# A change to a kernel

A Trainium2 kernel in Tile for eight cores. Each change is traced through the code before it is run; then its result is given, and at the end why.

## The inputs

From the reference program:

~~~python
kernel_name = 'mk_xattn_seq_d2_seqx_r4_294ca2'
~~~

The reference program's inputs, by name, type and shape, before any split over the cores:

~~~text
x: bfloat16 [16, 112, 320]
ctx_768: bfloat16 [16, 375, 192]
L0_xattn_Wq: bfloat16 [320, 320]
L0_xattn_Wk: bfloat16 [192, 320]
L0_xattn_Wv: bfloat16 [192, 320]
L0_xattn_Wq_ca: bfloat16 [4, 320]
L0_xattn_Wk_ca: bfloat16 [192, 320]
L0_xattn_Wv_ca: bfloat16 [192, 320]
L0_xattn_Wout: bfloat16 [320, 320]
L0_xattn_b_out: bfloat16 [320]
L1_xattn_Wq: bfloat16 [320, 320]
L1_xattn_Wk: bfloat16 [192, 320]
L1_xattn_Wv: bfloat16 [192, 320]
L1_xattn_Wo: bfloat16 [320, 320]
L1_xattn_bo: bfloat16 [320]
~~~

## The kernel

This version passes the check below.

~~~python
import concourse.bass as bass
from concourse import mybir
BF = mybir.dt.bfloat16
F32 = mybir.dt.float32
ALU = mybir.AluOpType
ACT = mybir.ActivationFunctionType
X = mybir.AxisListType.X
S = 112
KT = 107
H0, D0 = 8, 40
H1, D1 = 20, 16
def windows(ap, step, n, width):
    return bass.AP(tensor=ap.tensor, offset=ap.offset, ap=[ap.ap[0], (step, n), (1, width)])
def input_shard_spec():
    sh = (("core_a", "core_b", "hbm"), None, None)
    return {"x": sh, "ctx_768": sh}
def kernel(tc, ins, outs):
    nc = tc.nc
    x, ctx = ins["x"], ins["ctx_768"]
    sc0, sc1 = D0 ** -0.5, D1 ** -0.5
    PE, DVE, POOL, SC = nc.tensor, nc.vector, nc.gpsimd, nc.scalar
    with (
        tc.tile_pool(name="const", bufs=1) as cp,
        tc.tile_pool(name="work", bufs=2) as wp,
        tc.tile_pool(name="probs", bufs=6) as pp,
        tc.psum_pool(name="ps_s", bufs=2) as ps_s,
        tc.psum_pool(name="ps_u", bufs=1) as ps_u,
        tc.psum_pool(name="ps_m", bufs=3) as ps_m,
    ):
        ctx_sb = [cp.tile([125, 3, 192], BF, name=f"ctx{b}") for b in range(2)]
        x_sb = cp.tile([116, 2, 321], BF, name="x_sb")
        wk0 = cp.tile([96, 2, 344], BF, name="wk0")
        wv0 = cp.tile([96, 2, 320], BF, name="wv0")
        wk1 = cp.tile([96, 2, 384], BF, name="wk1")
        wv1 = cp.tile([96, 2, 320], BF, name="wv1")
        wca = cp.tile([96, 2, 2, 321], BF, name="wca")
        wq0 = cp.tile([KT, 3, 344], BF, name="wq0")
        wq1 = cp.tile([KT, 3, 384], BF, name="wq1")
        wo0 = cp.tile([KT, 3, 321], BF, name="wo0")
        wo1 = cp.tile([KT, 3, 320], BF, name="wo1")
        def ld96(eng, dst, name):
            eng.dma_start(out=dst, in_=ins[name][:, :].rearrange("(t p) n -> p t n", p=96))
        def ld107(eng, dst, name, bias=None):
            w = ins[name]
            eng.dma_start(out=dst[:, 0:2, 0:320], in_=w[0:214, :].rearrange("(t p) n -> p t n", p=KT))
            eng.dma_start(out=dst[0:106, 2, 0:320], in_=w[214:320, :])
            eng.dma_start(out=dst[106:107, 2, 0:320], in_=(bias if bias is not None else ins["L0_xattn_b_out"])[:].rearrange("(o n) -> o n", o=1))
        POOL.memset(x_sb[:, :, 320:321], 0.0)
        POOL.memset(wk0[:, :, 320:344], 0.0)
        POOL.memset(wq0[:, :, 320:344], 0.0)
        POOL.memset(wk1[:, :, 320:384], 0.0)
        POOL.memset(wq1[:, :, 320:384], 0.0)
        POOL.memset(wca[:, :, :, 320:321], 0.0)
        POOL.memset(wo0[:, :, 320:321], 0.0)
        for b in range(2):
            nc.sync.dma_start(out=ctx_sb[b][:], in_=ctx[b].rearrange("(p c) n -> p c n", c=3))
            if b == 0:
                nc.scalar.dma_start(out=x_sb[0:112, :, 0:320], in_=x[:, :, :].rearrange("b q n -> q b n"))
                nc.scalar.dma_start(out=x_sb[112:116, 0, 0:320], in_=ins["L0_xattn_Wq_ca"][:, :])
                nc.scalar.dma_start(out=x_sb[112:116, 1, 0:320], in_=ins["L0_xattn_Wq_ca"][:, :])
                ld96(nc.sync, wk0[:, :, 0:320], "L0_xattn_Wk")
                ld107(nc.scalar, wq0, "L0_xattn_Wq")
        ld96(nc.sync, wv0[:], "L0_xattn_Wv")
        ld96(nc.sync, wca[:, 0, :, 0:320], "L0_xattn_Wk_ca")
        ld96(nc.sync, wca[:, 1, :, 0:320], "L0_xattn_Wv_ca")
        ld107(nc.sync, wo0, "L0_xattn_Wout", ins["L0_xattn_b_out"])
        ld96(nc.sync, wk1[:, :, 0:320], "L1_xattn_Wk")
        ld96(nc.sync, wv1[:], "L1_xattn_Wv")
        ld107(nc.sync, wq1, "L1_xattn_Wq")
        ld107(nc.sync, wo1, "L1_xattn_Wo", ins["L1_xattn_bo"])
        ones = cp.tile([128, 896], BF, name="ones")
        ident = cp.tile([128, 128], BF, name="ident")
        sel = cp.tile([96, 2, 112], BF, name="sel")
        hm = cp.tile([KT, 3, 8], BF, name="hm")
        m32 = cp.tile([32, 8, 112], BF, name="m32")
        par = cp.tile([128, 2], F32, name="par")
        POOL.memset(ones[:], 1.0)
        def keep(out, in_, pattern, base, cm, op=ALU.is_ge):
            POOL.affine_select(out=out, in_=in_, compare_op=op, fill=0.0, base=base, pattern=pattern, channel_multiplier=cm)
        keep(ident[:], ones[:, 0:128], [[-1, 128]], 0, 1, ALU.is_equal)
        o224 = ones[0:96, 0:224].rearrange("p (t j) -> p t j", t=2)
        keep(sel[:], o224, [[-111 * 96, 2], [191, 112]], 0, -111)
        keep(sel[:], sel[:], [[111 * 96, 2], [-191, 112]], 110, 111)
        o24 = ones[0:KT, 0:24].rearrange("p (t j) -> p t j", t=3)
        keep(hm[:], o24, [[KT, 3], [-40, 8]], 0, 1)
        keep(hm[:], hm[:], [[-KT, 3], [40, 8]], 39, -1)
        o896 = ones[0:32, :].rearrange("p (t j) -> p t j", t=8)
        keep(m32[:], o896, [[-4, 8], [0, 112]], 0, 1)
        keep(m32[:], m32[:], [[4, 8], [0, 112]], 3, -1)
        g8 = cp.tile([128, 8], BF, name="g8")
        keep(g8[:], ones[:, 0:8], [[-16, 8]], 0, 1)
        keep(g8[:], g8[:], [[16, 8]], 15, -1)
        gv = g8[:].rearrange("p (s u) -> p u s", u=2)
        DVE.reduce_sum(par[:], gv, axis=X)
        vaug0 = [cp.tile([125, 3, H0, D0 + 1], BF, name=f"va0{b}") for b in range(2)]
        vaug1 = [cp.tile([125, 3, H1, D1 + 1], BF, name=f"va1{b}") for b in range(2)]
        xaug = cp.tile([112, 2, H0, D0 + 1], BF, name="xaug")
        for b in range(2):
            POOL.memset(vaug0[b][:, :, :, D0:], 1.0)
            POOL.memset(vaug1[b][:, :, :, D1:], 1.0)
        POOL.memset(xaug[:, :, :, D0:], 1.0)
        for b in range(2):
            POOL.tensor_copy(xaug[:, b, :, 0:D0], x_sb[0:112, b, 0:320].rearrange("p (h d) -> p h d", h=H0))
        ctxT = [cp.tile([96, 2, 3, 125], BF, name=f"ctxT{b}") for b in range(2)]
        caT = cp.tile([96, 2, 2, 4], BF, name="caT")
        xT = cp.tile([KT, 3, 228], BF, name="xT")
        def ctx_T(b, eng):
            pt = ps_m.tile([96, 2, 3, 126], BF, tag="m", name="pt")
            for t in range(2):
                for c in range(3):
                    PE.transpose(pt[:, t, c, 0:125], ctx_sb[b][:, c, 96 * t:96 * t + 96], ident[0:125, 0:125])
            if eng == 0:
                SC.copy(ctxT[b][:], pt[:, :, :, 0:125])
            else:
                DVE.tensor_copy(ctxT[b][:], pt[:, :, :, 0:125])
            POOL.tensor_copy(caT[:, :, b, 0:1], ctxT[b][:, :, 2, 123:124])
            POOL.tensor_copy(caT[:, :, b, 1:4], ctxT[b][:, :, :, 124])
        def x_T():
            pt = ps_m.tile([KT, 3, 228], BF, tag="m", name="ptx")
            for t in range(3):
                PE.transpose(pt[:, t, 0:116], x_sb[:, 0, KT * t:KT * t + KT], ident[0:116, 0:116])
                PE.transpose(pt[:, t, 116:228], x_sb[0:112, 1, KT * t:KT * t + KT], ident[0:112, 0:112])
            DVE.tensor_copy(xT[:], pt[:])
        def xTb(b, t):
            return xT[:, t, 0:112] if b == 0 else xT[:, t, 116:228]
        kT0 = [cp.tile([128, 4, 375], BF, name=f"kT0{b}") for b in range(2)]
        kT1 = [cp.tile([128, 3, 375], BF, name=f"kT1{b}") for b in range(2)]
        qT0 = cp.tile([128, 4, 224], BF, name="qT0")
        def evac(i, out, in_):
            if i == 0:
                SC.copy(out, in_)
            else:
                DVE.tensor_copy(out, in_)
        def k_proj0(b, t, e):
            pk = ps_m.tile([128, 375], F32, tag="m", name="pk")
            for k in range(2):
                for u in range(2):
                    h = 2 * t + u
                    PE.matmul(pk[64 * u:64 * u + 64, :], wk0[:, k, 40 * h:40 * h + 64],
                              ctxT[b][:, k].rearrange("p c n -> p (c n)"), start=(k == 0), stop=(k == 1))
            evac(e, kT0[b][:, t, :], pk[:])
        def q_proj0(t, e):
            pq = ps_m.tile([128, 224], F32, tag="m", name="pq")
            for k in range(3):
                n = 107 if k < 2 else 106
                for u in range(2):
                    h = 2 * t + u
                    PE.matmul(pq[64 * u:64 * u + 64, :].rearrange("p (b q) -> p b q", b=2), wq0[0:n, k, 40 * h:40 * h + 64],
                              windows(xT[0:n, k, 0:228], 116, 2, 112), start=(k == 0), stop=(k == 2))
            evac(e, qT0[:, t, :], pq[:])
        def v_proj(b, c, w, dst, nh, d, e):
            pv = ps_m.tile([125, 320], F32, tag="m", name="pv")
            for k in range(2):
                PE.matmul(pv[:], ctxT[b][:, k, c, :], w[:, k, :], start=(k == 0), stop=(k == 1))
            evac(e, dst[b][:, c, :, 0:d], pv[:].rearrange("p (h d) -> p h d", h=nh))
        def k_proj1(b, t, e):
            pk = ps_m.tile([128, 375], F32, tag="m", name="pk1")
            for k in range(2):
                PE.matmul(pk[:], wk1[:, k, 128 * t:128 * t + 128],
                          ctxT[b][:, k].rearrange("p c n -> p (c n)"), start=(k == 0), stop=(k == 1))
            evac(e, kT1[b][:, t, :], pk[:])
        gT = cp.tile([32, 224], BF, name="gT")
        blk = [cp.tile([32, 8, 112], BF, name=f"blk{b}") for b in range(2)]
        kblk = cp.tile([KT, 2, 3, 8, 4], BF, name="kblk")
        vblk = cp.tile([KT, 2, 3, 8, 4], BF, name="vblk")
        w2 = cp.tile([32, 2, 321], BF, name="w2")
        POOL.memset(w2[:, :, 320:321], 0.0)
        def g_proj():
            wb = cp.tile([KT, 3, 8, 4], BF, name="wb")
            POOL.tensor_mul(wb[:], xT[:, :, 112:116].unsqueeze(2).to_broadcast([KT, 3, 8, 4]),
                            hm[:].unsqueeze(3).to_broadcast([KT, 3, 8, 4]))
            pg = ps_m.tile([32, 2, 112], F32, tag="m", name="pg")
            for b in range(2):
                for k in range(3):
                    n = 107 if k < 2 else 106
                    PE.matmul(pg[:, b, :], wb[0:n, k].rearrange("p h t -> p (h t)"), xTb(b, k)[0:n], start=(k == 0), stop=(k == 2))
            DVE.tensor_copy(gT[:], pg[:].rearrange("p b q -> p (b q)"))
        def ca_blk(b):
            carep = wp.tile([96, 2, 8, 4], BF, name="carep")
            POOL.tensor_copy(carep[:], caT[:, :, b, :].unsqueeze(2).to_broadcast([96, 2, 8, 4]))
            pr = ps_m.tile([32, 112], F32, tag="m", name="pr")
            for k in range(2):
                PE.matmul(pr[:], carep[:, k].rearrange("p h t -> p (h t)"), sel[:, k, :], start=(k == 0), stop=(k == 1))
            rep = wp.tile([32, 112], BF, name="rep")
            DVE.tensor_copy(rep[:], pr[:])
            POOL.tensor_mul(blk[b][:], rep[:].unsqueeze(1).to_broadcast([32, 8, 112]), m32[:])
        def ca_kv():
            pc = ps_m.tile([KT, 2, 3, 8], F32, tag="m", name="pc")
            for kv in range(2):
                for m in range(3):
                    for k in range(2):
                        PE.matmul(pc[:, kv, m, :], wca[:, kv, k, KT * m:KT * m + KT],
                                  caT[:, k].rearrange("p b t -> p (b t)"), start=(k == 0), stop=(k == 1))
            cc = cp.tile([KT, 2, 3, 8], BF, name="cc")
            DVE.tensor_copy(cc[:], pc[:])
            for kv, dst in ((0, kblk), (1, vblk)):
                for b in range(2):
                    POOL.tensor_mul(dst[:, b], cc[:, kv, :, 4 * b:4 * b + 4].unsqueeze(2).to_broadcast([KT, 3, 8, 4]),
                                    hm[:].unsqueeze(3).to_broadcast([KT, 3, 8, 4]))
        def w2_proj(b):
            pw = ps_m.tile([32, 320], F32, tag="m", name="pw")
            for k in range(3):
                n = 107 if k < 2 else 106
                PE.matmul(pw[:], vblk[0:n, b, k].rearrange("p h t -> p (h t)"), wo0[0:n, k, 0:320], start=(k == 0), stop=(k == 2))
            DVE.tensor_copy(w2[:, b, 0:320], pw[:])
        def normalise(pu, nh, d, name, bias):
            r = wp.tile([112, nh], F32, name=f"r{name}")
            DVE.reciprocal(r[:], pu[:, :, d])
            o = wp.tile([112, 321], BF, name=f"o{name}")
            DVE.tensor_mul(o[:, 0:320].rearrange("p (h d) -> p h d", h=nh), pu[:, :, 0:d], r[:].unsqueeze(2).to_broadcast([112, nh, d]))
            POOL.memset(o[:, 320:321], bias)
            pt = ps_m.tile([KT, 3, 112], BF, tag="m", name="pto")
            for t in range(3):
                PE.transpose(pt[:, t, :], o[:, KT * t:KT * t + KT], ident[0:112, 0:112])
            oT = wp.tile([KT, 3, 112], BF, name=f"oT{name}")
            DVE.tensor_copy(oT[:], pt[:])
            return oT
        def attn0(b):
            pu = ps_u.tile([112, H0, D0 + 1], F32, tag="u", name="pu0")
            for t in range(4):
                s = ps_s.tile([128, 2, 512], F32, tag="s", name="s")
                for c in range(3):
                    for u in range(2):
                        PE.matmul(s[0:125, u, 112 * c:112 * c + 112], kT0[b][64 * u:64 * u + 40, t, 125 * c:125 * c + 125],
                                  qT0[64 * u:64 * u + 40, t, 112 * b:112 * b + 112], start=True, stop=True)
                p = pp.tile([125, 2, 336], BF, tag="p", name="p")
                SC.activation(p[:], s[0:125, :, 0:336], ACT.Exp, scale=sc0)
                for u in range(2):
                    for c in range(3):
                        n = 124 if c < 2 else 123
                        PE.matmul(pu[:, 2 * t + u, :], p[0:n, u, 112 * c:112 * c + 112], vaug0[b][0:n, c, 2 * t + u, :], start=(c == 0), stop=(c == 2))
            return normalise(pu, H0, D0, "h", 1.0)
        def attn_ca(b):
            s = ps_s.tile([128, 2, 512], F32, tag="s", name="sca")
            for u in range(2):
                PE.matmul(s[0:112, u, 0:448], gT[:, 112 * b:112 * b + 112], blk[b][:, 4 * u:4 * u + 4].rearrange("p h q -> p (h q)"), start=True, stop=True)
            p = wp.tile([112, 2, 448], BF, name="pca")
            SC.activation(p[:], s[0:112, :, 0:448], ACT.Exp, scale=sc0)
            pu = ps_u.tile([112, H0, D0 + 1], F32, tag="u", name="puc")
            for h in range(8):
                PE.matmul(pu[:, h, :], p[:, h // 4, 112 * (h % 4):112 * (h % 4) + 112], xaug[:, b, h, :], start=True, stop=True)
            cT = normalise(pu, H0, D0, "c", 0.0)
            pq = ps_m.tile([KT, 3, 112], F32, tag="m", name="pq2")
            for m in range(3):
                for k in range(3):
                    n = 107 if k < 2 else 106
                    PE.matmul(pq[:, m, :], wq0[0:n, k, KT * m:KT * m + KT], cT[0:n, k, :], start=(k == 0), stop=(k == 2))
            q2 = wp.tile([KT, 3, 112], BF, name="q2")
            DVE.tensor_copy(q2[:], pq[:])
            p2 = ps_m.tile([112, 32], F32, tag="m", name="ps2")
            for k in range(3):
                n = 107 if k < 2 else 106
                PE.matmul(p2[:], q2[0:n, k, :], kblk[0:n, b, k].rearrange("p h t -> p (h t)"), start=(k == 0), stop=(k == 2))
            mx = wp.tile([112, 8], F32, name="mx")
            p2v = p2[:].rearrange("p (h t) -> p h t", h=8)
            DVE.reduce_max(mx[:], p2v, axis=X)
            e2 = wp.tile([112, 8, 4], F32, name="e2")
            DVE.tensor_sub(e2[:], p2v, mx[:].unsqueeze(2).to_broadcast([112, 8, 4]))
            SC.activation(e2[:], e2[:], ACT.Exp, scale=sc0)
            sm = wp.tile([112, 8], F32, name="sm")
            DVE.reduce_sum(sm[:], e2[:], axis=X)
            DVE.reciprocal(sm[:], sm[:])
            n2 = wp.tile([112, 8, 4], BF, name="n2")
            DVE.tensor_mul(n2[:], e2[:], sm[:].unsqueeze(2).to_broadcast([112, 8, 4]))
            pt = ps_m.tile([32, 112], BF, tag="m", name="pt2")
            PE.transpose(pt[:], n2[:].rearrange("p h t -> p (h t)"), ident[0:112, 0:112])
            pT = wp.tile([32, 112], BF, name="pT2")
            DVE.tensor_copy(pT[:], pt[:])
            return pT
        x1 = cp.tile([112, 2, 320], BF, name="x1")
        qm = [cp.tile([128, 2, 3, 112], BF, name=f"qm{b}") for b in range(2)]
        def mid(b, hT, pT):
            p1 = ps_m.tile([KT, 3, 112], F32, tag="m", name="p1T")
            for m in range(3):
                for k in range(3):
                    PE.matmul(p1[:, m, :], wo0[:, k, KT * m:KT * m + KT], hT[:, k, :], start=(k == 0), stop=False)
                PE.matmul(p1[:, m, :], w2[:, b, KT * m:KT * m + KT], pT[:], start=False, stop=True)
            x1T = wp.tile([KT, 3, 112], BF, name="x1T")
            DVE.tensor_add(x1T[:], p1[:], xT[:, :, 0:112] if b == 0 else xT[:, :, 116:228])
            pq = ps_m.tile([128, 3, 112], F32, tag="m", name="pq1")
            for m in range(3):
                for k in range(3):
                    n = 107 if k < 2 else 106
                    PE.matmul(pq[:, m, :], wq1[0:n, k, 128 * m:128 * m + 128], x1T[0:n, k, :], start=(k == 0), stop=(k == 2))
            for u in range(2):
                DVE.tensor_scalar_mul(qm[b][:, u], pq[:], par[:, u:u + 1])
            p1n = ps_m.tile([112, 320], F32, tag="m", name="p1n")
            for k in range(3):
                PE.matmul(p1n[:], hT[:, k, :], wo0[:, k, 0:320], start=(k == 0), stop=False)
            PE.matmul(p1n[:], pT[:], w2[:, b, 0:320], start=False, stop=True)
            DVE.tensor_add(x1[:, b, :], p1n[:], x_sb[0:112, b, 0:320])
        y = [cp.tile([112, 320], BF, name=f"y{b}") for b in range(2)]
        ev = [cp.tile([112, 8, 320], BF, name=f"ev{b}") for b in range(2)]
        def attn1(b):
            pu = ps_u.tile([112, H1, D1 + 1], F32, tag="u", name="pu1")
            for sp in range(5):
                for u in range(2):
                    s = ps_s.tile([128, 2, 512], F32, tag="s", name="s1")
                    for c in range(3):
                        for j in range(2):
                            sl = 2 * sp + j
                            r, t = 32 * (sl % 4), sl // 4
                            PE.matmul(s[0:125, j, 112 * c:112 * c + 112], kT1[b][r:r + 32, t, 125 * c:125 * c + 125],
                                      qm[b][r:r + 32, u, t, :], start=True, stop=True)
                    p = pp.tile([125, 2, 336], BF, tag="p", name="p1")
                    SC.activation(p[:], s[0:125, :, 0:336], ACT.Exp, scale=sc1)
                    for j in range(2):
                        h = 2 * (2 * sp + j) + u
                        for c in range(3):
                            PE.matmul(pu[:, h, :], p[:, j, 112 * c:112 * c + 112], vaug1[b][:, c, h, :], start=(c == 0), stop=(c == 2))
            oT = normalise(pu, H1, D1, "o", 1.0)
            py = ps_m.tile([112, 320], F32, tag="m", name="py")
            for k in range(3):
                PE.matmul(py[:], oT[:, k, :], wo1[:, k, :], start=(k == 0), stop=(k == 2))
            DVE.tensor_add(y[b][:], py[:], x1[:, b, :])
        def send(b):
            with tc.collective(replica_groups=[list(range(8))], shared_outs=[ev[b][:]], sems=1) as cc:
                (recv,) = cc.sems
                cc.remote_dma_broadcast_einops(ev[b][:], y[b][:], remote_sem=recv, repeat="R p f -> S p R f")
                cc.wait_inc(recv, 16, acquire=[ev[b][:]])
            nc.sync.dma_start(out=outs[0][:, :, :].rearrange("(r b) q f -> b q r f", b=2)[b], in_=ev[b][:])
        ctx_T(0, 0)
        x_T()
        for t in range(4):
            k_proj0(0, t, t % 2)
            q_proj0(t, (t + 1) % 2)
        g_proj()
        ca_blk(0)
        for c in range(3):
            v_proj(0, c, wv0, vaug0, H0, D0, c % 2)
        ctx_T(1, 1)
        hT0 = attn0(0)
        ca_kv()
        w2_proj(0)
        pT0 = attn_ca(0)
        for t in range(4):
            k_proj0(1, t, 1)
        for c in range(3):
            v_proj(1, c, wv0, vaug0, H0, D0, 1)
        for t in range(3):
            k_proj1(0, t, 1)
        ca_blk(1)
        w2_proj(1)
        mid(0, hT0, pT0)
        hT1 = attn0(1)
        pT1 = attn_ca(1)
        for c in range(3):
            v_proj(0, c, wv1, vaug1, H1, D1, 1)
        attn1(0)
        mid(1, hT1, pT1)
        for t in range(3):
            k_proj1(1, t, 1)
        for c in range(3):
            v_proj(1, c, wv1, vaug1, H1, D1, 1)
        send(0)
        attn1(1)
        send(1)
~~~

## The check

Each version is built for the chip and then run in the instruction-level simulator with its race detector on. The run must end, and the outputs must be finite and agree with the reference within bounds. A version can fail by a data race, a semaphore race, a deadlock, NaN or inf, wrong values, a read of memory that it has not written, or a refusal by the build. The simulator fills memory that was never written with NaN and refuses most reads of bytes that still belong to an earlier tile. Tile gives a tile its slot at its first write; tiles of one tag take their slots in the order in which the code first writes them, while other ready work may be reordered; a deadlock over slots is found when the kernel is built.

## Change 1, to the kernel above

~~~diff
--- before.py
+++ after.py
@@ -6,7 +6,9 @@
 ACT = mybir.ActivationFunctionType
 X = mybir.AxisListType.X
 S = 112
-KT = 107
+KS = (106, 106, 109)
+KT = 109
+KX = (106, 106, 108)
 H0, D0 = 8, 40
 H1, D1 = 20, 16
 def windows(ap, step, n, width):
@@ -24,8 +26,8 @@
         tc.tile_pool(name="work", bufs=2) as wp,
         tc.tile_pool(name="probs", bufs=6) as pp,
         tc.psum_pool(name="ps_s", bufs=2) as ps_s,
-        tc.psum_pool(name="ps_u", bufs=1) as ps_u,
-        tc.psum_pool(name="ps_m", bufs=3) as ps_m,
+        tc.psum_pool(name="ps_u", bufs=2) as ps_u,
+        tc.psum_pool(name="ps_m", bufs=2) as ps_m,
     ):
         ctx_sb = [cp.tile([125, 3, 192], BF, name=f"ctx{b}") for b in range(2)]
         x_sb = cp.tile([116, 2, 321], BF, name="x_sb")
@@ -37,37 +39,43 @@
         wq0 = cp.tile([KT, 3, 344], BF, name="wq0")
         wq1 = cp.tile([KT, 3, 384], BF, name="wq1")
         wo0 = cp.tile([KT, 3, 321], BF, name="wo0")
-        wo1 = cp.tile([KT, 3, 320], BF, name="wo1")
+        wo1 = cp.tile([128, 5, 320], BF, name="wo1")
+        warm = cp.tile([128, 512], BF, name="warm")
         def ld96(eng, dst, name):
             eng.dma_start(out=dst, in_=ins[name][:, :].rearrange("(t p) n -> p t n", p=96))
-        def ld107(eng, dst, name, bias=None):
-            w = ins[name]
-            eng.dma_start(out=dst[:, 0:2, 0:320], in_=w[0:214, :].rearrange("(t p) n -> p t n", p=KT))
-            eng.dma_start(out=dst[0:106, 2, 0:320], in_=w[214:320, :])
-            eng.dma_start(out=dst[106:107, 2, 0:320], in_=(bias if bias is not None else ins["L0_xattn_b_out"])[:].rearrange("(o n) -> o n", o=1))
+        def ld107(eng, dst, name):
+            w = ins[name][:, :]
+            src = bass.AP(tensor=w.tensor, offset=w.offset, ap=[(320, 108), (106 * 320, 3), (1, 320)])
+            eng.dma_start(out=dst[0:108, :, 0:320], in_=src)
+        DVE.memset(warm[:], 0.0)
+        SC.preload_act_table(ACT.Exp)
         POOL.memset(x_sb[:, :, 320:321], 0.0)
         POOL.memset(wk0[:, :, 320:344], 0.0)
         POOL.memset(wq0[:, :, 320:344], 0.0)
+        nc.sync.dma_start(out=ctx_sb[0][:], in_=ctx[0].rearrange("(p c) n -> p c n", c=3))
+        ld96(nc.sync, wk0[:, :, 0:320], "L0_xattn_Wk")
+        nc.sync.dma_start(out=x_sb[0:112, :, 0:320], in_=x[:, :, :].rearrange("b q n -> q b n"))
+        nc.sync.dma_start(out=x_sb[112:116, 0, 0:320], in_=ins["L0_xattn_Wq_ca"][:, :])
+        ld107(nc.sync, wq0, "L0_xattn_Wq")
+        ld96(nc.sync, wv0[:], "L0_xattn_Wv")
+        nc.sync.dma_start(out=ctx_sb[1][:], in_=ctx[1].rearrange("(p c) n -> p c n", c=3))
+        POOL.memset(wca[:, :, :, 320:321], 0.0)
+        POOL.memset(wo0[:, :, 320:321], 0.0)
         POOL.memset(wk1[:, :, 320:384], 0.0)
         POOL.memset(wq1[:, :, 320:384], 0.0)
-        POOL.memset(wca[:, :, :, 320:321], 0.0)
-        POOL.memset(wo0[:, :, 320:321], 0.0)
-        for b in range(2):
-            nc.sync.dma_start(out=ctx_sb[b][:], in_=ctx[b].rearrange("(p c) n -> p c n", c=3))
-            if b == 0:
-                nc.scalar.dma_start(out=x_sb[0:112, :, 0:320], in_=x[:, :, :].rearrange("b q n -> q b n"))
-                nc.scalar.dma_start(out=x_sb[112:116, 0, 0:320], in_=ins["L0_xattn_Wq_ca"][:, :])
-                nc.scalar.dma_start(out=x_sb[112:116, 1, 0:320], in_=ins["L0_xattn_Wq_ca"][:, :])
-                ld96(nc.sync, wk0[:, :, 0:320], "L0_xattn_Wk")
-                ld107(nc.scalar, wq0, "L0_xattn_Wq")
-        ld96(nc.sync, wv0[:], "L0_xattn_Wv")
         ld96(nc.sync, wca[:, 0, :, 0:320], "L0_xattn_Wk_ca")
         ld96(nc.sync, wca[:, 1, :, 0:320], "L0_xattn_Wv_ca")
-        ld107(nc.sync, wo0, "L0_xattn_Wout", ins["L0_xattn_b_out"])
+        ld107(nc.sync, wo0, "L0_xattn_Wout")
+        nc.sync.dma_start(out=wo0[108:109, 2, 0:320], in_=ins["L0_xattn_b_out"][:].rearrange("(o n) -> o n", o=1))
         ld96(nc.sync, wk1[:, :, 0:320], "L1_xattn_Wk")
         ld96(nc.sync, wv1[:], "L1_xattn_Wv")
         ld107(nc.sync, wq1, "L1_xattn_Wq")
-        ld107(nc.sync, wo1, "L1_xattn_Wo", ins["L1_xattn_bo"])
+        def ld_wo1():
+            POOL.memset(wo1[:], 0.0)
+            w = ins["L1_xattn_Wo"][:, :].rearrange("(g j i) n -> j i g n", j=4, i=16)
+            for j in range(4):
+                nc.sync.dma_start(out=wo1[32 * j:32 * j + 16, :, :], in_=w[j])
+            nc.sync.dma_start(out=wo1[16:17, 0, :], in_=ins["L1_xattn_bo"][:].rearrange("(o n) -> o n", o=1))
         ones = cp.tile([128, 896], BF, name="ones")
         ident = cp.tile([128, 128], BF, name="ident")
         sel = cp.tile([96, 2, 112], BF, name="sel")
@@ -82,8 +90,8 @@
         keep(sel[:], o224, [[-111 * 96, 2], [191, 112]], 0, -111)
         keep(sel[:], sel[:], [[111 * 96, 2], [-191, 112]], 110, 111)
         o24 = ones[0:KT, 0:24].rearrange("p (t j) -> p t j", t=3)
-        keep(hm[:], o24, [[KT, 3], [-40, 8]], 0, 1)
-        keep(hm[:], hm[:], [[-KT, 3], [40, 8]], 39, -1)
+        keep(hm[:], o24, [[106, 3], [-40, 8]], 0, 1)
+        keep(hm[:], hm[:], [[-106, 3], [40, 8]], 39, -1)
         o896 = ones[0:32, :].rearrange("p (t j) -> p t j", t=8)
         keep(m32[:], o896, [[-4, 8], [0, 112]], 0, 1)
         keep(m32[:], m32[:], [[4, 8], [0, 112]], 3, -1)
@@ -93,7 +101,7 @@
         gv = g8[:].rearrange("p (s u) -> p u s", u=2)
         DVE.reduce_sum(par[:], gv, axis=X)
         vaug0 = [cp.tile([125, 3, H0, D0 + 1], BF, name=f"va0{b}") for b in range(2)]
-        vaug1 = [cp.tile([125, 3, H1, D1 + 1], BF, name=f"va1{b}") for b in range(2)]
+        vaug1 = [cp.tile([125, 3, H1, 32], BF, name=f"va1{b}") for b in range(2)]
         xaug = cp.tile([112, 2, H0, D0 + 1], BF, name="xaug")
         for b in range(2):
             POOL.memset(vaug0[b][:, :, :, D0:], 1.0)
@@ -113,13 +121,11 @@
                 SC.copy(ctxT[b][:], pt[:, :, :, 0:125])
             else:
                 DVE.tensor_copy(ctxT[b][:], pt[:, :, :, 0:125])
-            POOL.tensor_copy(caT[:, :, b, 0:1], ctxT[b][:, :, 2, 123:124])
-            POOL.tensor_copy(caT[:, :, b, 1:4], ctxT[b][:, :, :, 124])
         def x_T():
             pt = ps_m.tile([KT, 3, 228], BF, tag="m", name="ptx")
             for t in range(3):
-                PE.transpose(pt[:, t, 0:116], x_sb[:, 0, KT * t:KT * t + KT], ident[0:116, 0:116])
-                PE.transpose(pt[:, t, 116:228], x_sb[0:112, 1, KT * t:KT * t + KT], ident[0:112, 0:112])
+                PE.transpose(pt[:, t, 0:116], x_sb[:, 0, 106 * t:106 * t + KT], ident[0:116, 0:116])
+                PE.transpose(pt[:, t, 116:228], x_sb[0:112, 1, 106 * t:106 * t + KT], ident[0:112, 0:112])
             DVE.tensor_copy(xT[:], pt[:])
         def xTb(b, t):
             return xT[:, t, 0:112] if b == 0 else xT[:, t, 116:228]
@@ -142,7 +148,7 @@
         def q_proj0(t, e):
             pq = ps_m.tile([128, 224], F32, tag="m", name="pq")
             for k in range(3):
-                n = 107 if k < 2 else 106
+                n = KX[k]
                 for u in range(2):
                     h = 2 * t + u
                     PE.matmul(pq[64 * u:64 * u + 64, :].rearrange("p (b q) -> p b q", b=2), wq0[0:n, k, 40 * h:40 * h + 64],
@@ -164,23 +170,26 @@
         kblk = cp.tile([KT, 2, 3, 8, 4], BF, name="kblk")
         vblk = cp.tile([KT, 2, 3, 8, 4], BF, name="vblk")
         w2 = cp.tile([32, 2, 321], BF, name="w2")
-        POOL.memset(w2[:, :, 320:321], 0.0)
+        wb = cp.tile([KT, 3, 8, 4], BF, name="wb")
+        cc = cp.tile([KT, 2, 3, 8], BF, name="cc")
+        carep = [cp.tile([96, 2, 8, 4], BF, name=f"carep{b}") for b in range(2)]
         def g_proj():
-            wb = cp.tile([KT, 3, 8, 4], BF, name="wb")
             POOL.tensor_mul(wb[:], xT[:, :, 112:116].unsqueeze(2).to_broadcast([KT, 3, 8, 4]),
                             hm[:].unsqueeze(3).to_broadcast([KT, 3, 8, 4]))
-            pg = ps_m.tile([32, 2, 112], F32, tag="m", name="pg")
-            for b in range(2):
-                for k in range(3):
-                    n = 107 if k < 2 else 106
-                    PE.matmul(pg[:, b, :], wb[0:n, k].rearrange("p h t -> p (h t)"), xTb(b, k)[0:n], start=(k == 0), stop=(k == 2))
-            DVE.tensor_copy(gT[:], pg[:].rearrange("p b q -> p (b q)"))
+            yield
+            pg = ps_m.tile([32, 224], F32, tag="m", name="pg")
+            for k in range(3):
+                PE.matmul(pg[:].rearrange("p (b q) -> p b q", b=2), wb[0:KX[k], k].rearrange("p h t -> p (h t)"),
+                          windows(xT[0:KX[k], k, 0:228], 116, 2, 112), start=(k == 0), stop=(k == 2))
+            DVE.tensor_copy(gT[:], pg[:])
+        def ca_tok(b):
+            POOL.tensor_copy(caT[:, :, b, 0:1], ctxT[b][:, :, 2, 123:124])
+            POOL.tensor_copy(caT[:, :, b, 1:4], ctxT[b][:, :, :, 124])
+            POOL.tensor_copy(carep[b][:], caT[:, :, b, :].unsqueeze(2).to_broadcast([96, 2, 8, 4]))
         def ca_blk(b):
-            carep = wp.tile([96, 2, 8, 4], BF, name="carep")
-            POOL.tensor_copy(carep[:], caT[:, :, b, :].unsqueeze(2).to_broadcast([96, 2, 8, 4]))
             pr = ps_m.tile([32, 112], F32, tag="m", name="pr")
             for k in range(2):
-                PE.matmul(pr[:], carep[:, k].rearrange("p h t -> p (h t)"), sel[:, k, :], start=(k == 0), stop=(k == 1))
+                PE.matmul(pr[:], carep[b][:, k].rearrange("p h t -> p (h t)"), sel[:, k, :], start=(k == 0), stop=(k == 1))
             rep = wp.tile([32, 112], BF, name="rep")
             DVE.tensor_copy(rep[:], pr[:])
             POOL.tensor_mul(blk[b][:], rep[:].unsqueeze(1).to_broadcast([32, 8, 112]), m32[:])
@@ -189,169 +198,235 @@
             for kv in range(2):
                 for m in range(3):
                     for k in range(2):
-                        PE.matmul(pc[:, kv, m, :], wca[:, kv, k, KT * m:KT * m + KT],
+                        PE.matmul(pc[:, kv, m, :], wca[:, kv, k, 106 * m:106 * m + KT],
                                   caT[:, k].rearrange("p b t -> p (b t)"), start=(k == 0), stop=(k == 1))
-            cc = cp.tile([KT, 2, 3, 8], BF, name="cc")
             DVE.tensor_copy(cc[:], pc[:])
             for kv, dst in ((0, kblk), (1, vblk)):
                 for b in range(2):
                     POOL.tensor_mul(dst[:, b], cc[:, kv, :, 4 * b:4 * b + 4].unsqueeze(2).to_broadcast([KT, 3, 8, 4]),
                                     hm[:].unsqueeze(3).to_broadcast([KT, 3, 8, 4]))
         def w2_proj(b):
-            pw = ps_m.tile([32, 320], F32, tag="m", name="pw")
+            pw = ps_m.tile([32, 321], F32, tag="m", name="pw")
             for k in range(3):
-                n = 107 if k < 2 else 106
-                PE.matmul(pw[:], vblk[0:n, b, k].rearrange("p h t -> p (h t)"), wo0[0:n, k, 0:320], start=(k == 0), stop=(k == 2))
-            DVE.tensor_copy(w2[:, b, 0:320], pw[:])
-        def normalise(pu, nh, d, name, bias):
-            r = wp.tile([112, nh], F32, name=f"r{name}")
-            DVE.reciprocal(r[:], pu[:, :, d])
+                PE.matmul(pw[:], vblk[0:KX[k], b, k].rearrange("p h t -> p (h t)"), wo0[0:KX[k], k, :], start=(k == 0), stop=(k == 2))
+            DVE.tensor_copy(w2[:, b, :], pw[:])
+        hT, pT, x1T = [None] * 2, [None] * 2, [None] * 2
+        qm = [cp.tile([128, 2, 3, 112], BF, name=f"qm{b}") for b in range(2)]
+        y = [cp.tile([112, 320], BF, name=f"y{b}") for b in range(2)]
+        ev = [cp.tile([112, 8, 320], BF, name=f"ev{b}") for b in range(2)]
+        def normalise(pu, name, bias, res, i):
+            r = wp.tile([112, 8], F32, name=f"r{name}")
+            DVE.reciprocal(r[:], pu[:, :, D0])
             o = wp.tile([112, 321], BF, name=f"o{name}")
-            DVE.tensor_mul(o[:, 0:320].rearrange("p (h d) -> p h d", h=nh), pu[:, :, 0:d], r[:].unsqueeze(2).to_broadcast([112, nh, d]))
+            DVE.tensor_mul(o[:, 0:320].rearrange("p (h d) -> p h d", h=8), pu[:, :, 0:D0], r[:].unsqueeze(2).to_broadcast([112, 8, D0]))
             POOL.memset(o[:, 320:321], bias)
+            yield
             pt = ps_m.tile([KT, 3, 112], BF, tag="m", name="pto")
             for t in range(3):
-                PE.transpose(pt[:, t, :], o[:, KT * t:KT * t + KT], ident[0:112, 0:112])
+                PE.transpose(pt[:, t, :], o[:, 106 * t:106 * t + KT], ident[0:112, 0:112])
             oT = wp.tile([KT, 3, 112], BF, name=f"oT{name}")
             DVE.tensor_copy(oT[:], pt[:])
-            return oT
-        def attn0(b):
-            pu = ps_u.tile([112, H0, D0 + 1], F32, tag="u", name="pu0")
-            for t in range(4):
-                s = ps_s.tile([128, 2, 512], F32, tag="s", name="s")
+            res[i] = oT
+        class Unit:
+            pass
+        def unit0(b, t, st):
+            un = Unit()
+            def scores():
+                un.s = ps_s.tile([128, 2, 512], F32, tag="s", name="s")
                 for c in range(3):
                     for u in range(2):
-                        PE.matmul(s[0:125, u, 112 * c:112 * c + 112], kT0[b][64 * u:64 * u + 40, t, 125 * c:125 * c + 125],
+                        PE.matmul(un.s[0:125, u, 112 * c:112 * c + 112], kT0[b][64 * u:64 * u + 40, t, 125 * c:125 * c + 125],
                                   qT0[64 * u:64 * u + 40, t, 112 * b:112 * b + 112], start=True, stop=True)
-                p = pp.tile([125, 2, 336], BF, tag="p", name="p")
-                SC.activation(p[:], s[0:125, :, 0:336], ACT.Exp, scale=sc0)
+            def exp():
+                un.p = pp.tile([125, 2, 336], BF, tag="p", name="p")
+                SC.activation(un.p[:], un.s[0:125, :, 0:336], ACT.Exp, scale=sc0)
+            def pv():
+                if t == 0:
+                    st["u"] = ps_u.tile([112, H0, D0 + 1], F32, tag="u", name="pu0")
+                pu = st["u"]
                 for u in range(2):
                     for c in range(3):
                         n = 124 if c < 2 else 123
-                        PE.matmul(pu[:, 2 * t + u, :], p[0:n, u, 112 * c:112 * c + 112], vaug0[b][0:n, c, 2 * t + u, :], start=(c == 0), stop=(c == 2))
-            return normalise(pu, H0, D0, "h", 1.0)
-        def attn_ca(b):
-            s = ps_s.tile([128, 2, 512], F32, tag="s", name="sca")
-            for u in range(2):
-                PE.matmul(s[0:112, u, 0:448], gT[:, 112 * b:112 * b + 112], blk[b][:, 4 * u:4 * u + 4].rearrange("p h q -> p (h q)"), start=True, stop=True)
-            p = wp.tile([112, 2, 448], BF, name="pca")
-            SC.activation(p[:], s[0:112, :, 0:448], ACT.Exp, scale=sc0)
-            pu = ps_u.tile([112, H0, D0 + 1], F32, tag="u", name="puc")
-            for h in range(8):
-                PE.matmul(pu[:, h, :], p[:, h // 4, 112 * (h % 4):112 * (h % 4) + 112], xaug[:, b, h, :], start=True, stop=True)
-            cT = normalise(pu, H0, D0, "c", 0.0)
+                        PE.matmul(pu[:, 2 * t + u, :], un.p[0:n, u, 112 * c:112 * c + 112], vaug0[b][0:n, c, 2 * t + u, :], start=(c == 0), stop=(c == 2))
+            un.scores, un.exp, un.pv = scores, exp, pv
+            return un
+        def unit_ca(b):
+            un = Unit()
+            def scores():
+                un.s = ps_s.tile([128, 2, 512], F32, tag="s", name="sca")
+                for u in range(2):
+                    PE.matmul(un.s[0:112, u, 0:448], gT[:, 112 * b:112 * b + 112], blk[b][:, 4 * u:4 * u + 4].rearrange("p h q -> p (h q)"), start=True, stop=True)
+            def exp():
+                un.p = wp.tile([112, 2, 448], BF, name="pca")
+                SC.activation(un.p[:], un.s[0:112, :, 0:448], ACT.Exp, scale=sc0)
+            def pv():
+                un.u = ps_u.tile([112, H0, D0 + 1], F32, tag="u", name="puc")
+                for h in range(8):
+                    PE.matmul(un.u[:, h, :], un.p[:, h // 4, 112 * (h % 4):112 * (h % 4) + 112], xaug[:, b, h, :], start=True, stop=True)
+            un.scores, un.exp, un.pv = scores, exp, pv
+            return un
+        def ca_chain(b, un):
+            res = [None]
+            yield from normalise(un.u, "c", 0.0, res, 0)
+            cT = res[0]
+            yield
             pq = ps_m.tile([KT, 3, 112], F32, tag="m", name="pq2")
             for m in range(3):
                 for k in range(3):
-                    n = 107 if k < 2 else 106
-                    PE.matmul(pq[:, m, :], wq0[0:n, k, KT * m:KT * m + KT], cT[0:n, k, :], start=(k == 0), stop=(k == 2))
+                    PE.matmul(pq[:, m, :], wq0[0:KX[k], k, 106 * m:106 * m + KT], cT[0:KX[k], k, :], start=(k == 0), stop=(k == 2))
             q2 = wp.tile([KT, 3, 112], BF, name="q2")
             DVE.tensor_copy(q2[:], pq[:])
+            yield
             p2 = ps_m.tile([112, 32], F32, tag="m", name="ps2")
             for k in range(3):
-                n = 107 if k < 2 else 106
-                PE.matmul(p2[:], q2[0:n, k, :], kblk[0:n, b, k].rearrange("p h t -> p (h t)"), start=(k == 0), stop=(k == 2))
+                PE.matmul(p2[:], q2[0:KX[k], k, :], kblk[0:KX[k], b, k].rearrange("p h t -> p (h t)"), start=(k == 0), stop=(k == 2))
             mx = wp.tile([112, 8], F32, name="mx")
             p2v = p2[:].rearrange("p (h t) -> p h t", h=8)
             DVE.reduce_max(mx[:], p2v, axis=X)
             e2 = wp.tile([112, 8, 4], F32, name="e2")
             DVE.tensor_sub(e2[:], p2v, mx[:].unsqueeze(2).to_broadcast([112, 8, 4]))
             SC.activation(e2[:], e2[:], ACT.Exp, scale=sc0)
+            yield
             sm = wp.tile([112, 8], F32, name="sm")
             DVE.reduce_sum(sm[:], e2[:], axis=X)
             DVE.reciprocal(sm[:], sm[:])
             n2 = wp.tile([112, 8, 4], BF, name="n2")
             DVE.tensor_mul(n2[:], e2[:], sm[:].unsqueeze(2).to_broadcast([112, 8, 4]))
+            yield
             pt = ps_m.tile([32, 112], BF, tag="m", name="pt2")
             PE.transpose(pt[:], n2[:].rearrange("p h t -> p (h t)"), ident[0:112, 0:112])
-            pT = wp.tile([32, 112], BF, name="pT2")
-            DVE.tensor_copy(pT[:], pt[:])
-            return pT
-        x1 = cp.tile([112, 2, 320], BF, name="x1")
-        qm = [cp.tile([128, 2, 3, 112], BF, name=f"qm{b}") for b in range(2)]
-        def mid(b, hT, pT):
+            pT[b] = wp.tile([32, 112], BF, name="pT2")
+            DVE.tensor_copy(pT[b][:], pt[:])
+        def mid(b):
             p1 = ps_m.tile([KT, 3, 112], F32, tag="m", name="p1T")
             for m in range(3):
                 for k in range(3):
-                    PE.matmul(p1[:, m, :], wo0[:, k, KT * m:KT * m + KT], hT[:, k, :], start=(k == 0), stop=False)
-                PE.matmul(p1[:, m, :], w2[:, b, KT * m:KT * m + KT], pT[:], start=False, stop=True)
-            x1T = wp.tile([KT, 3, 112], BF, name="x1T")
-            DVE.tensor_add(x1T[:], p1[:], xT[:, :, 0:112] if b == 0 else xT[:, :, 116:228])
+                    PE.matmul(p1[:, m, :], wo0[0:KS[k], k, 106 * m:106 * m + KT], hT[b][0:KS[k], k, :], start=(k == 0), stop=False)
+                PE.matmul(p1[:, m, :], w2[:, b, 106 * m:106 * m + KT], pT[b][:], start=False, stop=True)
+            x1T[b] = wp.tile([KT, 3, 112], BF, name="x1T")
+            DVE.tensor_add(x1T[b][:], p1[:], xT[:, :, 0:112] if b == 0 else xT[:, :, 116:228])
+            yield
             pq = ps_m.tile([128, 3, 112], F32, tag="m", name="pq1")
             for m in range(3):
                 for k in range(3):
-                    n = 107 if k < 2 else 106
-                    PE.matmul(pq[:, m, :], wq1[0:n, k, 128 * m:128 * m + 128], x1T[0:n, k, :], start=(k == 0), stop=(k == 2))
+                    PE.matmul(pq[:, m, :], wq1[0:KX[k], k, 128 * m:128 * m + 128], x1T[b][0:KX[k], k, :], start=(k == 0), stop=(k == 2))
             for u in range(2):
                 DVE.tensor_scalar_mul(qm[b][:, u], pq[:], par[:, u:u + 1])
-            p1n = ps_m.tile([112, 320], F32, tag="m", name="p1n")
+        def unit1(b, sp, u, st):
+            un = Unit()
+            def scores():
+                un.s = ps_s.tile([128, 2, 512], F32, tag="s", name="s1")
+                for c in range(3):
+                    for j in range(2):
+                        sl = 2 * sp + j
+                        r, t = 32 * (sl % 4), sl // 4
+                        PE.matmul(un.s[0:125, j, 112 * c:112 * c + 112], kT1[b][r:r + 32, t, 125 * c:125 * c + 125],
+                                  qm[b][r:r + 32, u, t, :], start=True, stop=True)
+            def exp():
+                un.p = pp.tile([125, 2, 336], BF, tag="p", name="p1")
+                SC.activation(un.p[:], un.s[0:125, :, 0:336], ACT.Exp, scale=sc1)
+                st["p", u] = un.p
+            def pv():
+                if u == 0:
+                    return
+                pu = ps_u.tile([128, 112], F32, tag="u", name="pu1")
+                for c in range(3):
+                    for j in range(4):
+                        PE.matmul(pu[32 * j:32 * j + 32, :], vaug1[b][:, c, 4 * sp + j, :], st["p", j % 2][:, j // 2, 112 * c:112 * c + 112],
+                                  start=(c == 0), stop=(c == 2))
+                r = wp.tile([128, 112], F32, name="r1")
+                DVE.reciprocal(r[:], pu[:])
+                rs = wp.tile([128, 112], F32, name="rs1")
+                DVE.stream_shuffle(rs[:], r[:], [16] * 32)
+                DVE.tensor_mul(oT1[b][:, sp, :], pu[:], rs[:])
+            un.scores, un.exp, un.pv = scores, exp, pv
+            return un
+        oT1 = [cp.tile([128, 5, 112], BF, name=f"oT1{b}") for b in range(2)]
+        py = [None] * 2
+        def out_base(b):
+            py[b] = ps_m.tile([112, 320], F32, tag="m", name="py")
             for k in range(3):
-                PE.matmul(p1n[:], hT[:, k, :], wo0[:, k, 0:320], start=(k == 0), stop=False)
-            PE.matmul(p1n[:], pT[:], w2[:, b, 0:320], start=False, stop=True)
-            DVE.tensor_add(x1[:, b, :], p1n[:], x_sb[0:112, b, 0:320])
-        y = [cp.tile([112, 320], BF, name=f"y{b}") for b in range(2)]
-        ev = [cp.tile([112, 8, 320], BF, name=f"ev{b}") for b in range(2)]
-        def attn1(b):
-            pu = ps_u.tile([112, H1, D1 + 1], F32, tag="u", name="pu1")
-            for sp in range(5):
-                for u in range(2):
-                    s = ps_s.tile([128, 2, 512], F32, tag="s", name="s1")
-                    for c in range(3):
-                        for j in range(2):
-                            sl = 2 * sp + j
-                            r, t = 32 * (sl % 4), sl // 4
-                            PE.matmul(s[0:125, j, 112 * c:112 * c + 112], kT1[b][r:r + 32, t, 125 * c:125 * c + 125],
-                                      qm[b][r:r + 32, u, t, :], start=True, stop=True)
-                    p = pp.tile([125, 2, 336], BF, tag="p", name="p1")
-                    SC.activation(p[:], s[0:125, :, 0:336], ACT.Exp, scale=sc1)
-                    for j in range(2):
-                        h = 2 * (2 * sp + j) + u
-                        for c in range(3):
-                            PE.matmul(pu[:, h, :], p[:, j, 112 * c:112 * c + 112], vaug1[b][:, c, h, :], start=(c == 0), stop=(c == 2))
-            oT = normalise(pu, H1, D1, "o", 1.0)
-            py = ps_m.tile([112, 320], F32, tag="m", name="py")
-            for k in range(3):
-                PE.matmul(py[:], oT[:, k, :], wo1[:, k, :], start=(k == 0), stop=(k == 2))
-            DVE.tensor_add(y[b][:], py[:], x1[:, b, :])
+                PE.matmul(py[b][:], hT[b][0:KS[k], k, :], wo0[0:KS[k], k, 0:320], start=(k == 0), stop=False)
+            PE.matmul(py[b][:], pT[b][:], w2[:, b, 0:320], start=False, stop=False)
+        def out_proj(b, gs):
+            for g in gs:
+                PE.matmul(py[b][:], oT1[b][:, g, :], wo1[:, g, :], start=False, stop=(g == 4))
+            if 4 in gs:
+                DVE.tensor_add(y[b][:], py[b][:], x_sb[0:112, b, 0:320])
         def send(b):
             with tc.collective(replica_groups=[list(range(8))], shared_outs=[ev[b][:]], sems=1) as cc:
                 (recv,) = cc.sems
                 cc.remote_dma_broadcast_einops(ev[b][:], y[b][:], remote_sem=recv, repeat="R p f -> S p R f")
                 cc.wait_inc(recv, 16, acquire=[ev[b][:]])
             nc.sync.dma_start(out=outs[0][:, :, :].rearrange("(r b) q f -> b q r f", b=2)[b], in_=ev[b][:])
-        ctx_T(0, 0)
-        x_T()
-        for t in range(4):
-            k_proj0(0, t, t % 2)
-            q_proj0(t, (t + 1) % 2)
-        g_proj()
-        ca_blk(0)
-        for c in range(3):
-            v_proj(0, c, wv0, vaug0, H0, D0, c % 2)
-        ctx_T(1, 1)
-        hT0 = attn0(0)
-        ca_kv()
-        w2_proj(0)
-        pT0 = attn_ca(0)
-        for t in range(4):
-            k_proj0(1, t, 1)
-        for c in range(3):
-            v_proj(1, c, wv0, vaug0, H0, D0, 1)
-        for t in range(3):
-            k_proj1(0, t, 1)
-        ca_blk(1)
-        w2_proj(1)
-        mid(0, hT0, pT0)
-        hT1 = attn0(1)
-        pT1 = attn_ca(1)
-        for c in range(3):
-            v_proj(0, c, wv1, vaug1, H1, D1, 1)
-        attn1(0)
-        mid(1, hT1, pT1)
-        for t in range(3):
-            k_proj1(1, t, 1)
-        for c in range(3):
-            v_proj(1, c, wv1, vaug1, H1, D1, 1)
-        send(0)
-        attn1(1)
-        send(1)
+        st0 = [{}, {}]
+        units = [unit0(0, 0, st0[0]), unit0(0, 1, st0[0])]
+        uc = [unit_ca(0), unit_ca(1)]
+        units += [unit0(0, 2, st0[0]), unit0(0, 3, st0[0]), uc[0], unit0(1, 0, st0[1]), unit0(1, 1, st0[1]), unit0(1, 2, st0[1]), unit0(1, 3, st0[1]), uc[1]]
+        for b in range(2):
+            for sp in range(5):
+                st = {}
+                units += [unit1(b, sp, 0, st), unit1(b, sp, 1, st)]
+        def norm0(b):
+            return normalise(st0[b]["u"], "h", 1.0, hT, b)
+        fill = {
+            0: [lambda: k_proj0(0, 2, 1), lambda: q_proj0(2, 0), lambda: v_proj(0, 0, wv0, vaug0, H0, D0, 1), lambda: v_proj(0, 1, wv0, vaug0, H0, D0, 0), lambda: v_proj(0, 2, wv0, vaug0, H0, D0, 1)],
+            1: [lambda: k_proj0(0, 3, 1), lambda: q_proj0(3, 0), g_proj, lambda: ca_blk(0)],
+            2: [lambda: ctx_T(1, 1), lambda: ca_tok(1)],
+            3: [lambda: k_proj0(1, 0, 1), lambda: v_proj(1, 0, wv0, vaug0, H0, D0, 1), lambda: ca_kv()],
+            4: [lambda: k_proj0(1, 1, 1), lambda: v_proj(1, 1, wv0, vaug0, H0, D0, 1), lambda: norm0(0)],
+            5: [lambda: k_proj0(1, 2, 1), lambda: v_proj(1, 2, wv0, vaug0, H0, D0, 0), lambda: ca_chain(0, uc[0])],
+            6: [lambda: k_proj0(1, 3, 1), lambda: w2_proj(0), lambda: k_proj1(0, 0, 0), lambda: ca_blk(1)],
+            7: [lambda: k_proj1(0, 1, 1), lambda: v_proj(0, 0, wv1, vaug1, H1, D1, 0)],
+            8: [lambda: k_proj1(0, 2, 1), lambda: v_proj(0, 1, wv1, vaug1, H1, D1, 0)],
+            9: [lambda: v_proj(0, 2, wv1, vaug1, H1, D1, 0), lambda: norm0(1)],
+            10: [lambda: w2_proj(1), lambda: ca_chain(1, uc[1])],
+            11: [lambda: out_base(0)],
+            12: [lambda: k_proj1(1, 0, 1)],
+            13: [lambda: k_proj1(1, 1, 1)],
+            14: [lambda: k_proj1(1, 2, 1)],
+            15: [lambda: v_proj(1, 0, wv1, vaug1, H1, D1, 1)],
+            16: [lambda: v_proj(1, 1, wv1, vaug1, H1, D1, 1)],
+            17: [lambda: v_proj(1, 2, wv1, vaug1, H1, D1, 1), lambda: mid(1)],
+            21: [lambda: out_proj(0, range(5)), lambda: send(0)],
+            23: [lambda: out_base(1)],
+            27: [lambda: out_proj(1, range(3))],
+        }
+        def body():
+            for _ in range(8):
+                pw = ps_m.tile([128, 512], F32, tag="m", name="pwarm")
+                PE.matmul(pw[:], warm[:, 0:128], warm[:], start=True, stop=True)
+            ctx_T(0, 0)
+            ca_tok(0)
+            x_T()
+            k_proj0(0, 0, 1)
+            q_proj0(0, 0)
+            units[0].scores()
+            k_proj0(0, 1, 1)
+            q_proj0(1, 0)
+            live = []
+            n = len(units)
+            for i in range(n):
+                if i == 9:
+                    for g in live:
+                        for _ in g:
+                            pass
+                    live = []
+                    for _ in mid(0):
+                        pass
+                units[i].exp()
+                if i + 1 < n:
+                    units[i + 1].scores()
+                for f in fill.get(i, []):
+                    g = f()
+                    if g is not None:
+                        live.append(g)
+                for g in list(live):
+                    if next(g, "end") == "end":
+                        live.remove(g)
+                units[i].pv()
+                if i == 0:
+                    ld_wo1()
+            out_proj(1, (3, 4))
+            send(1)
+        body()
~~~

### Trace

1. Hunks in order.
   - Chunking goes from 107-row chunks to `106 * t` with widths `KS`, `KX`, `KT = 109`.
   - `ps_u` goes from 1 to 2 slots and `ps_m` from 3 to 2.
   - `wo1` becomes `[128, 5, 320]`; `warm` is new.
   - `ld107` becomes one overlapping DMA, and bias rows move.
   - Loads move to `nc.sync`; `ld_wo1` is late.
   - `hm` is rebuilt with stride 106; `vaug1` is 32 wide.
   - `caT` copies move to `ca_tok`; the `cp` tiles `wb` and `cc` are now allocated outside their functions, and `carep` moves from `wp` to `cp`; `w2` gets column 320 from a matmul.
   - Attention is split into `scores`/`exp`/`pv` units. Layer 1 writes its result transposed into `pu1 [128, 112]`.
   - `py` is opened early by `out_base` and closed by `out_proj`; `x1` is gone.
   - `fill` and `body` give a new issue order.

2. PSUM space. `s` is `[128, 2, 512]` F32, two banks, times 2 slots = 4. `ps_u` takes 2, `ps_m` 2, total 8 of 8. The widest `m` tile is `pwarm`, 512 × 4 = 2048 B, exactly a bank. `pu0` is 8 × 41 × 4 = 1312 B; `pt` in `ctx_T` is 1512 B. Everything fits. SBUF grows by a few KiB only.

3. Does `ld107` fill what is read? Row p of chunk t is weight row 106t + p, p < 108. Chunk 2 ends at 212 + 107 = 319, the last row. Contraction uses 106, 106, 108 rows, covering 0..105, 106..211, 212..319 once each. The bias of `wo0` sits at row 108 of chunk 2. `hT` there comes from `o` column 212 + 108 = 320, set by `POOL.memset(o[:, 320:321], bias)` to 1.0. `KS[2] = 109` includes it. Row 108 of `wq0` and `wq1` is unwritten in columns 0..319, but all their reads stop at `KX[k]`.

4. Column reads reach 106·2 + 109 = 321. `x_sb`, `wca`, `wo0` and `wq0` all have column 320 memset. `w2` column 320 now comes from `wo0[0:KX[k], k, :]`, zero there, copied by `DVE.tensor_copy(w2[:, b, :], pw[:])`. The dropped load of `x_sb[112:116, 1]` has no reader: the second transpose takes `x_sb[0:112, 1, ...]`. No unwritten byte is read.

5. `hm` is one where 0 ≤ p + 106t − 40h ≤ 39. Overlap rows 106..108 of chunks 0 and 1 duplicate features, but `wb`, `vblk` and `kblk` contract only `0:KX[k]`. Nothing is counted twice.

6. Layer 1 head order. `exp` stores `st["p", u]`, whose slice j is head 2(2sp + j) + u = 4sp + 2j + u. `pv` for j in 0..3 takes `st["p", j % 2][:, j // 2]`, so the head is 4sp + 2(j//2) + j%2 = 4sp + j, matching `vaug1[b][:, c, 4 * sp + j, :]`. Operands are `[125, 32]` and `[125, 112]`; the output is 32 partitions at 32j. Four groups are open at once in one bank. The Trainium skill's PSUM page gives the bits and `first_mm` clearing per bank × quadrant, so groups in separate quadrants are independent. All four contract from SBUF partition 0, so they are not different row tiles.

7. Are rows 16..31 of each quadrant defined? `vaug1[b][:, :, :, D1:]` memsets columns 16..31 to 1.0, so those rows hold the denominator. `reciprocal` of all 128 rows also inverts value rows, which would be inf only for an exact zero sum; random data does not give that. `stream_shuffle` with `[16] * 32` spreads row 16 within each 32-partition group. `tensor_mul` has one PSUM and one SBUF input, which is legal. Row 16 becomes 1; `wo1[16:17, 0, :]` is the bias and the other rows 16..31 are zero from the memset. `"(g j i) n -> j i g n"` puts weight row 64g + 16j + i at partition 32j + i, group g: head 4g + j. It agrees with `oT1`.

8. Fill timing. Units: 0–3 layer 0 b=0, 4 `uc[0]`, 5–8 b=1, 9 `uc[1]`, 10–19 layer 1 b=0, 20–29 b=1.
   - Trip 0 issues scores(1), needing t=1: projected before the loop. t=2 and 3 come in trips 0 and 1, before their scores in trips 1 and 2.
   - scores(4) is in trip 3; `g_proj` steps in trips 1 and 2, so `gT` exists, and `blk[0]` from trip 1.
   - scores(5..8) in trips 4..7 need `kT0[1]` t=0..3 from trips 3..6. `vaug0[1]` is complete in trip 5 before pv(5).
   - `ca_blk(1)` is trip 6, scores(9) trip 8.

9. The generators. `ca_chain(0)` starts in trip 5 after pv(4). It steps through trips 5..8 and is drained at `if i == 9`, so `pT[0]`, `hT[0]` and `w2` (trip 6) exist before `mid(0)`. `qm[0]` then precedes scores(10) in trip 9. `norm0(1)` runs in trips 9 and 10; `ca_chain(1)` in 10..15; `mid(1)` in 17 and 18; scores(20) in 19. `kT1[1]` is complete in trip 14, `vaug1[1]` in 17. `next(g, "end")` returns None on a plain yield, so only finished generators are removed.

10. Tag "u": `pu0` b=0 is last read in trip 4, `puc` in 5. `pu0` b=1 starts in pv(5), needing the first slot, already released. `puc` b=1 in pv(9) follows. `pu1` starts in pv(11), after the normalises of trips 9 and 10. No wait points forward.

11. Could `py[0]`, held from trip 11 to 21 in a two-slot pool, deadlock? Between them come `pq2`, `ps2`, `pt2`, `k_proj1(1)`, `v_proj(1)`, `p1T`, `pq1`. Each has its last reader issued before the next `m` tile is first written: `evac`, `tensor_sub`, both `tensor_scalar_mul`. One free slot suffices, slots coming from a free pool. `out_proj(0)` needs `oT1[0][:, 4]` from pv(19), which needs no `m` slot. After `py[1]` in trip 23 no further `m` tile is written. A strictly rotating allocator would make later `m` tiles wait for `py[0]`; that is the residual risk.

12. Output accumulation: `out_base` starts with k == 0 and never stops. `out_proj` continues with `start=False` and stops at g = 4. Trip 27 does groups 0..2, ready since pv(25); groups 3 and 4 come after the loop. No other tile shares that bank, so no `first_mm` clears its bits. `y` adds `x_sb`, and both biases have been included.

13. Slots in SBUF pools. `oTh` and `pT2` each have two tiles and two slots, held to the end of their use. "p" has six slots with about three live. `s` tile i+1 reuses the slot of i−1, whose exp was issued earlier. `send(0)` waits on `y[0]`; later compute needs nothing from `ev[0]`. `wo1` DMAs overlap the `POOL.memset(wo1[:], 0.0)` bytes but are tracked as writes to the same tile. `preload_act_table` has no operand; the Trainium skill does not say how it is spelled.

14. Weighing: chunk algebra, head order, trip order and slots all close. The riskiest new access is the long-lived `py` in `ps_m`, closed by each other `m` tile being evacuated right after its matmuls. Next is the reciprocal over all rows of `pu1`, closed for rows 16..31 of each quadrant by the memset of `vaug1` columns 16..31 and resting on the random data for the value rows. The forecast is a pass.

Verdict before the run: it passes the check (chance of passing: 77 in 100).

### Result

The version passed the check.

## Why change 1 passed

A near version read memory that it had not written, or went out of bounds:

~~~text
concourse.bass_interp.WorkerFailure: Worker process crashed during simulation: 1 (exit code 1), 2 (exit code 1), 3 (exit code 1), 4 (exit code 1), 5 (exit code 1), 6 (exit code 1), 7 (exit code 1), 8 (exit code 1)
Worker 1 raised RuntimeError: Attempt to read data for sbuf tensor kT00_182 (id: 35) accessed memory that's uninitialized
(The other workers' errors are in this exception's `raised`, and on stderr.)
~~~

From that version to this one:

~~~diff
--- before.py
+++ after.py
@@ -371,8 +371,8 @@
             return normalise(st0[b]["u"], "h", 1.0, hT, b)
         fill = {
-            0: [lambda: k_proj0(0, 1, 1), lambda: q_proj0(1, 0), lambda: v_proj(0, 0, wv0, vaug0, H0, D0, 1), lambda: v_proj(0, 1, wv0, vaug0, H0, D0, 0), g_proj],
-            1: [lambda: k_proj0(0, 2, 1), lambda: q_proj0(2, 0), lambda: v_proj(0, 2, wv0, vaug0, H0, D0, 1), lambda: ca_blk(0)],
-            2: [lambda: k_proj0(0, 3, 1), lambda: q_proj0(3, 0), lambda: ca_kv()],
-            3: [lambda: ctx_T(1, 1), lambda: k_proj0(1, 0, 1), lambda: v_proj(1, 0, wv0, vaug0, H0, D0, 1)],
+            0: [lambda: k_proj0(0, 2, 1), lambda: q_proj0(2, 0), lambda: v_proj(0, 0, wv0, vaug0, H0, D0, 1), lambda: v_proj(0, 1, wv0, vaug0, H0, D0, 0), lambda: v_proj(0, 2, wv0, vaug0, H0, D0, 1)],
+            1: [lambda: k_proj0(0, 3, 1), lambda: q_proj0(3, 0), g_proj, lambda: ca_blk(0)],
+            2: [lambda: ctx_T(1, 1), lambda: ca_tok(1)],
+            3: [lambda: k_proj0(1, 0, 1), lambda: v_proj(1, 0, wv0, vaug0, H0, D0, 1), lambda: ca_kv()],
             4: [lambda: k_proj0(1, 1, 1), lambda: v_proj(1, 1, wv0, vaug0, H0, D0, 1), lambda: norm0(0)],
             5: [lambda: k_proj0(1, 2, 1), lambda: v_proj(1, 2, wv0, vaug0, H0, D0, 0), lambda: ca_chain(0, uc[0])],
@@ -403,4 +403,6 @@
             q_proj0(0, 0)
             units[0].scores()
+            k_proj0(0, 1, 1)
+            q_proj0(1, 0)
             live = []
             n = len(units)
@@ -413,7 +415,7 @@
                     for _ in mid(0):
                         pass
+                units[i].exp()
                 if i + 1 < n:
                     units[i + 1].scores()
-                units[i].exp()
                 for f in fill.get(i, []):
                     g = f()
@@ -426,6 +428,4 @@
                 if i == 0:
                     ld_wo1()
-                if i == 3:
-                    ca_tok(1)
             out_proj(1, (3, 4))
             send(1)
~~~

The order most easily broken is projection before scores. In trip i the body issues `units[i + 1].scores()` before it runs `fill.get(i, [])`, so anything those scores read must come from before the loop, from an earlier trip or, for `qm[0]` of unit 10, from the `if i == 9` block that stands ahead of them. Unit 1 reads `kT0[0]` and `qT0` at t=1. Here `k_proj0(0, 1, 1)` and `q_proj0(1, 0)` stand before `live = []`. `fill` trip 0 makes t=2, read by scores(2) in trip 1, and trip 1 makes t=3, read by scores(3) in trip 2. Batch 1 keeps the same lead: t=0 in trip 3, scores(5) in trip 4.

In the near version `fill` trip 0 held `k_proj0(0, 1, 1)`, behind scores(1) of the same trip. Tile takes dependencies from the order in which the code writes accesses, so a later write cannot feed an earlier read. The message names `kT00_182`, which is `kT0[0]` by `name=f"kT0{b}"`. The reader is likely scores(1), since t=0 was projected before `units[0].scores()`; the message does not name the instruction. t=2 and t=3 were each one trip late too (not run beyond the crash).

The deciding rule is the code's trace order plus the checker's refusal of unwritten bytes.

On a chip. No chip run of this version is shown, and a pass in the simulator leaves that open.

The trace in hindsight. The forecast was right. Step 8 decided it: "needing t=1: projected before the loop", with t=2 and t=3 each one trip ahead of their scores. Step 11's list of `m` tiles between the two ends of `py[0]` leaves out `pto` of `ca_chain(1)`, written in trip 11 after `out_base(0)`; its copy follows directly, so the argument stands. Step 8 also never checks that `ca_tok(1)` in trip 2 precedes `ca_kv` in trip 3; it does. The result settles that the build accepts `preload_act_table`, which step 13 left open. Step 7's claim that no value sum is exactly zero rested on a guess about the data.

To carry over. When a software-pipelined loop issues the next unit's reads before the current trip's fill work, check for every unit that its operands are written before the loop, in an earlier trip or ahead of those reads in the same trip, starting with unit 1.
